# A change to a kernel

A Trainium2 kernel in raw Bass. Each change is traced through the code before it is run; then its result is given, and at the end why.

## The inputs

The reference program's inputs, by name, type and shape:

~~~text
x: float32 [8, 256, 512]
ctx_1024: float32 [8, 256, 256]
fside_BxSx2_0: float32 [8, 256, 2]
g_xattn: float32 [2]
g_ffn: float32 [2]
L0_xattn_Wq: float32 [512, 512]
L0_xattn_Wkv: float32 [256, 1024]
L0_xattn_Wout: float32 [512, 512]
L0_xattn_bout: float32 [512]
L0_ffn_w_gate: float32 [16, 512]
L0_ffn_wg: float32 [16, 512, 352]
L0_ffn_wu: float32 [16, 512, 352]
L0_ffn_wd: float32 [16, 352, 512]
L0_ffn_sg: float32 [512, 704]
L0_ffn_su: float32 [512, 704]
L0_ffn_sd: float32 [704, 512]
L1_xattn_Wq: float32 [512, 512]
L1_xattn_bq: float32 [512]
L1_xattn_Wk: float32 [256, 512]
L1_xattn_bk: float32 [512]
L1_xattn_Wv: float32 [256, 512]
L1_xattn_bv: float32 [512]
L1_xattn_Wkv_dca: float32 [256, 1024]
L1_xattn_bkv_dca: float32 [1024]
L1_xattn_qn_w: float32 [32]
L1_xattn_qn_b: float32 [32]
L1_xattn_kn_w: float32 [32]
L1_xattn_kn_b: float32 [32]
L1_xattn_kn_dca_w: float32 [32]
L1_xattn_kn_dca_b: float32 [32]
L1_xattn_Wo: float32 [512, 512]
L1_xattn_bo: float32 [512]
L1_ffn_gate_w: float32 [8, 512]
L1_ffn_W: float32 [512, 512]
L1_ffn_atoms: float32 [64, 4096]
L1_ffn_expert_atom_weights: float32 [8, 64]
L1_ffn_importance: float32 [8, 4096]
L1_ffn_mask_idx: int32 [4096]
~~~

## The kernel

This version passes the check below. Parts that the changes do not touch are left out, as marked.

~~~python
from contextlib import ExitStack
import numpy as np
import concourse.bass as bass
from concourse import mybir
F32 = mybir.dt.float32
F32R = mybir.dt.float32r
BF16 = mybir.dt.bfloat16
I32 = mybir.dt.int32
U32 = mybir.dt.uint32
ALU = mybir.AluOpType
ACT = mybir.ActivationFunctionType
AX = mybir.AxisListType
P = 128
D = 512
KD = D // P
CD = 256
KC = CD // P
B = 8
S = 256
T = B * S
NT = T // P
BT = S // P
# ... lines 23 to 32 left out
    def __init__(self, filled, freed, items, before=0):
        assert items % len(filled) == 0 and before % len(filled) == 0
        self.before = before // len(filled)
        self.filled, self.freed, self.k, self.per = filled, freed, len(filled), items // len(filled)
# ... lines 37 to 49 left out
    def sem(name):
        taken.append(nc.alloc_semaphore(prefix + name))
        return taken[-1]
    return sem
def r32(ap):
    return ap.bitcast(F32)
# ... lines 56 to 67 left out
        eng.scalar_tensor_tensor(out=y, in0=a, scalar=1.5, in1=y, op0=ALU.add, op1=ALU.mult).then_inc(sem, c.inc())
def layer_norm_scales(eng, sem, c, x, st, w, out, tiles=slice(0, NT)):
# ... lines 70 to 73 left out
def layer_norm_scalars(eng, sem, c, st, w, out, tiles=slice(0, NT)):
# ... lines 75 to 80 left out
    eng.scalar_tensor_tensor(out=w[1], in0=w[1], scalar=0.25, in1=w[1],
                             op0=ALU.mult, op1=ALU.mult).then_inc(sem, c.inc())
    eng.wait_ge(sem, c.now)
    eng.scalar_tensor_tensor(out=w[0], in0=w[0], scalar=1.0 / D, in1=w[1],
                             op0=ALU.mult, op1=ALU.add).then_inc(sem, c.inc())
# ... lines 86 to 90 left out
    eng.scalar_tensor_tensor(out=out[:, :, 1], in0=w[2], scalar=-0.5, in1=w[3],
                             op0=ALU.mult, op1=ALU.mult).then_inc(sem, c.inc())
# ... lines 93 to 98 left out
        self.I = wg.shape[2]
# ... lines 100 to 127 left out
        sem = semaphores(nc, ctx, "su_")
# ... lines 129 to 145 left out
def split_weights(nc, name, parts, raw, sync, vector, gpsimd, scalar=None):
    with ExitStack() as ctx:
        sem = semaphores(nc, ctx, name)
# ... lines 149 to 190 left out
    sb = lambda name, shape, dt=F32: ctx.enter_context(nc.sbuf_tensor(name, shape, dt))
# ... lines 192 to 195 left out
    sem = semaphores(nc, ctx, "rt_")
# ... lines 197 to 217 left out
        eng.scalar_tensor_tensor(out=A, in0=U, scalar=-HI, in1=A, op0=ALU.mult, op1=ALU.add).then_inc(vdone, c.inc())
        eng.wait_ge(vdone, c.now)
        eng.scalar_tensor_tensor(out=A, in0=U, scalar=-LO, in1=A, op0=ALU.mult, op1=ALU.add).then_inc(vdone, c.inc())
# ... lines 221 to 238 left out
def rope_attention(nc, core, ctx_d, pos, Wq, Wkv, Wout, bout, gate, add_column, columns_added, split):
    H, HD = 32, 16
    R = 2 * HD
    PAIRS = H // 2
# ... lines 243 to 248 left out
    NP_, NPT = 4, 10
    NW_ = 3
# ... lines 251 to 257 stand in the diff
                31: (("O1", 0, 2),), 32: (("O1", 2, 4),)}
# ... lines 259 to 265 stand in the diff
    LOW_AT = {-11: 0, -10: 1, -7: 2, -6: 3}
    COLUMN_AT = {3: 0, 7: 1, 11: 2, 15: 3}
    SPLIT_AT, NRAW, NHIGH = -6, 4, 3
# ... lines 269 to 286 left out
    with ExitStack() as ctx:
        sb = lambda name, shape, dt=F32: ctx.enter_context(nc.sbuf_tensor("a_" + name, shape, dt))
        sem = semaphores(nc, ctx, "a_")
        wq, wkv, wo = sb("wq", [P, KD, D]), sb("wkv", [P, KC, 2 * D]), sb("wo", [P, KD, D])
        CS = sb("cs", [P, NT, 2, 2 * 8])
# ... lines 292 to 298 stand in the diff
        hlq, hlk = sb("hlq", [P, 2, H, 2, HD]), sb("hlk", [P, 2, H, 2, HD])
        qT, qS, kT = [sb(n, [P, QUADS, S], F32R) for n in ("qT", "qS", "kT")]
        V = [sb(f"V{i}", [P, BT, PAIRS * VW]) for i in range(2)]
        nm = sb("nm", [P, 4, 2, BT])
        den, rec = sb("den", [P, H, BT]), sb("rec", [P, H, BT])
        Pr = sb("P", [P, NP_, BT, S])
        PT = sb("PT", [P, NPT, BT, S])
        recw, recT = sb("recw", [P, 2, BT, OH, HD]), sb("recT", [P, 2, S])
        aT = [sb(f"aT{i}", [P, NO, S]) for i in range(2)]
        W = [ctx.enter_context(nc.psum_tensor(f"a_W{i}", [P, 512], F32)) for i in range(NW_)]
# ... lines 309 to 315 left out
        ctx_loaded, xn_ready = sem("ctx_loaded"), sem("xn_ready")
# ... lines 317 to 331 left out
        def bank(it):
            return W[number[it] % NW_]
        def filled(eng, it):
            eng.wait_ge(Wf, number[it] + 1)
        def freed(it):
            return We[number[it] % NW_], 1
        def is_freed(eng, it):
            eng.wait_ge(We[number[it] % NW_], number[it] // NW_ + 1)
# ... lines 340 to 361 left out
        @block.sync
# ... lines 363 to 371 stand in the diff
                quads = slice(QUADS // 2 * i, QUADS // 2 * (i + 1))
                for r in range(0, P, HD):
                    src = r + HD if r % R == 0 else r - HD
                    eng.dma_start(r32(qS[r:r + HD, quads, :]), r32(qT[src:src + HD, quads, :])).then_inc(swapped[i], 16)
# ... lines 376 to 385 left out
            def keep_piece(i):
# ... lines 387 to 390 left out
                eng.dma_start(split.parts[s, 0, 0:n, c:c + k * m],
                              r32(phigh[0:n, i % NHIGH, 0:k * m])).then_inc(phigh_out[i % NHIGH], 16)
# ... lines 393 to 400 left out
            eng.wait_ge(bias_set, 3)
# ... lines 402 to 408 stand in the diff
                        exchange(b, "ab".index(n[-1]))
                keep_piece(s - SPLIT_AT - 1)
                load_piece(s - SPLIT_AT + 2)
            for i in range(NRAW):
                eng.wait_ge(plow_out[i], 16 * ((split.count - 1 - i) // NRAW + 1))
            for i in range(NHIGH):
                eng.wait_ge(phigh_out[i], 16 * ((split.count - 1 - i) // NHIGH + 1))
        @block.gpsimd
        def _(eng):
# ... lines 418 to 437 left out
            def split_piece(i):
# ... lines 439 to 441 left out
                raw, high = praw[0:n, i % NRAW, :], phigh[0:n, i % NHIGH, :]
# ... lines 443 to 559 left out
        def _(eng):
# ... lines 561 to 569 left out
            def turned_back(g):
                eng.wait_ge(turned[1], g + 1)
                until_weighted(eng, g)
                eng.activation(PT[:, (2 * g + 1) % NPT, :, :].rearrange("p t s -> p (t s)"), T_[1][:, :],
                               ACT.Copy).then_inc(pt_done[1], 1)
            def turned_denominators(n):
# ... lines 576 to 588 stand in the diff
                if b:
                    filled(eng, (b - 1, "Q1"))
                eng.activation(xT[:, :, t * P:(t + 1) * P], bank((b, n))[:, :].rearrange("p (k n) -> p k n", k=KD),
                               ACT.Copy).then_inc(*freed((b, n)))
            def high_part(b, n):
# ... lines 594 to 596 left out
                eng.activation(part(n, 0).bitcast(F32R), as_part(rot[:, n % 2, :]), ACT.Copy).then_inc(hi_done, 1)
            def unit(b, n):
                filled(eng, (b, n))
                until_scored(eng, b, "ab".index(n[-1]))
                eng.activation(unit_target(n), bank((b, n))[:, :].rearrange("p (g n) -> p g n", g=QUADS // 2),
                               ACT.Copy).then_inc(*freed((b, n)))
            def values(b, n):
                filled(eng, (b, n))
                ge(eng, weighted_done, NO * (b - 1))
                eng.activation(V[b % 2][:, int(n[1]), :].rearrange("p (a c e) -> p a c e", c=3, e=HD)[:, :, 0:3:2, :],
                               bank((b, n))[:, :].rearrange("p (a c e) -> p a c e", c=2, e=HD),
                               ACT.Copy).then_inc(*freed((b, n)))
            sines(eng)
            eng.wait_ge(consts, 3)
            for s in range(FIRST, LAST):
# ... lines 612 to 618 left out
# ... lines 619 to 626 stand in the diff
# ... lines 627 to 630 left out
        def _(eng):
            def free(it):
                ge(eng, We[number[it] % NW_], number[it] // NW_)
            def turn(it, srcs):
                free(it)
                at = 0
                for s_ in srcs:
                    m = eng.transpose(bank(it)[:, at:at + P], s_, core.ident[:, :])
                    at += P
                m.then_inc(Wf, 1)
            def product(it, terms, i, j, with_bias=False):
# ... lines 642 to 647 left out
                if last and with_bias:
                    eng.wait_ge(bias_set, 3)
                    eng.wait_ge(bias_in, 16)
                    m = eng.matmul(bank(it)[:, :], ones[:, :], bias[:, :], start=False, stop=True)
                if last:
                    m.then_inc(Wf, 1)
# ... lines 654 to 662 stand in the diff
                    turn(it, [xn[:, t, tok(k)] for k in range(KD)])
                if n[0] == "Q":
                    t = int(n[1])
                    is_freed(eng, (b, f"X{t}"))
                    eng.wait_ge(wq_ready, 1)
# ... lines 668 to 674 stand in the diff
                    i, q0 = ROTATED.index(n[0:2]), QUADS // 2 * "ab".index(n[-1])
                    eng.wait_ge(lo_done, 4 * b + i + 1)
                    hl = (hlq if n[0] == "q" else hlk)[:, i // 2]
                    turn(it, [hl[:, 4 * q:4 * q + 4, :, :].rearrange("p h s e -> p (h s e)")
# ... lines 679 to 740 left out
def chosen_part(eng, sem, c, p, n, tri, gt, eq):
    a = p.unsqueeze(2).to_broadcast([P, p.shape[1], n, n])
    b = p.unsqueeze(3).to_broadcast([P, p.shape[1], n, n])
# ... lines 744 to 746 left out
# ... lines 747 to 753 stand in the diff
    BLOCK = P
    DENSE = SHARED * NT
    NR = (T * K + E * (BLOCK - 1)) // BLOCK
    NU = DENSE + NR
    REGION = T
    PADS = E * REGION
    GE = I + E
    GATE, UP, DOWN = KD * GE, KD * I, J * D
    RAW = GATE + UP + DOWN
    NW = 3
    GT = 4
# ... lines 765 to 776 left out
    NRAW, NHIGH, NLOW = 3, 4, 2
# ... lines 778 to 788 left out
    core.xn_rows, core.y_rows = xn_rows, y_rows
    slots = nc.dram_tensor("b_slots", [PADS + BLOCK, 2], F32, kind="Internal").ap()
    with ExitStack() as ctx:
        sb = lambda n, shape, dt=F32: ctx.enter_context(nc.sbuf_tensor("b_" + n, shape, dt))
        sem = semaphores(nc, ctx, "b_")
        sems = lambda n, k=2: [sem(f"{n}{c}") for c in range(k)]
        wh, wl = sb("wh", [P, NW, RAW], F32R), sb("wl", [P, NW, RAW], F32R)
        xg = sb("xg", [P, XR, D])
        xh, xl = sb("xh", [P, 2, KD, P], F32R), sb("xl", [P, 2, KD, P], F32R)
        silu, act = sb("silu", [P, 2, I]), sb("act", [P, 2, J * P])
        ah, al = sb("ah", [P, 2, J * P], F32R), sb("al", [P, 2, J * P], F32R)
# ... lines 800 to 806 stand in the diff
# ... lines 807 to 829 left out
        R = ctx.enter_context(nc.psum_tensor("b_R", [P, 512], F32))
# ... lines 831 to 834 left out
        counts = R[:, 0:GT * E]
# ... lines 836 to 842 stand in the diff
            sem(n) for n in ("cleared", "zero_set", "empty_set", "rows_cleared", "slots_cleared")]
        consts = sem("consts")
        xn_ready, turned, x_hi, x_lo = sem("xn_ready"), sem("turned"), sem("x_hi"), sem("x_lo")
# ... lines 846 to 879 left out
        def _(eng):
            def weights(s):
# ... lines 882 to 892 left out
                for i, w in enumerate((wh, wl)):
# ... lines 894 to 898 left out
                    eng.dma_start(r[0:TAIL, GATE + UP + 2 * D:RAW],
                                  p_[0:TAIL, 2 * KD * I + 2 * D:]).then_inc(rest_in[s % NW], 16)
# ... lines 901 to 914 left out
            def entries(r):
# ... lines 916 to 922 stand in the diff
            eng.dma_start(y_rows[T:T + BLOCK, :], zero[:, :]).then_inc(rows_cleared, 16)
# ... lines 924 to 929 left out
            for u in range(-4, DENSE + 1):
                if u + 4 < NT:
                    v = u + 4
                    eng.wait_ge(xn_ready, v + 1)
# ... lines 934 to 1051 left out
        def _(eng):
# ... lines 1053 to 1135 left out
            def turn_plan():
                eng.wait_ge(plan_ready, 1)
# ... lines 1138 to 1147 stand in the diff
                if 0 <= u + 1 < NU:
# ... lines 1149 to 1160 left out
        def _(eng):
# ... lines 1162 to 1190 left out
            def map_high(i):
                eng.wait_ge(mraw_in[i % NRAW], 16 * (i // NRAW + 1))
                ge(eng, mhigh_out[i % NHIGH], 16 * (i // NHIGH))
                eng.activation(mhigh[:, i % NHIGH], mraw[:, i % NRAW, :].rearrange("p (r e) -> p e r", e=ME),
                               ACT.Copy).then_inc(mhigh_done, 1)
            def keep_map(i):
# ... lines 1197 to 1199 left out
                eng.dma_start(core.maps[0, k, :, c],
                              r32(mhigh[:, i % NHIGH]).rearrange("p e r -> p (e r)")).then_inc(mhigh_out[i % NHIGH], 16)
                eng.dma_start(core.maps[1, k, :, c],
                              mlow[:, i % NLOW].rearrange("p e r -> p (e r)")).then_inc(mlow_out[i % NLOW], 16)
# ... lines 1204 to 1212 stand in the diff
                if u + 2 < NT or SECOND <= u + 2 < NU:
# ... lines 1214 to 1223 left out
                if u == 22:
                    eng.wait_ge(plan_turned, 1)
                    eng.activation(plan_i[:, :, :].rearrange("o a n -> o (a n)"), R[0:1, 0:4 * P],
                                   ACT.Copy).then_inc(plan_known, 1)
# ... lines 1228 to 1236 left out
        def _(eng):
            c = Count()
            bc = lambda a: a.unsqueeze(2).to_broadcast([P, GT, E])
            def normed(v):
# ... lines 1241 to 1243 left out
                eng.tensor_scalar(xg[:, row(v), :], core.X[:, v, :], lnsc[:, v, 0:1], lnsc[:, v, 1:2],
                                  ALU.mult, ALU.add).then_inc(xn_ready, 1)
# ... lines 1246 to 1252 stand in the diff
                eng.wait_ge(x_hi, turns(v))
                if v >= KEPT:
                    ge(eng, up_done, v - 1)
                eng.tensor_tensor(low.rearrange("p k n -> p (k n)"), XT[:, :],
                                  r32(high).rearrange("p k n -> p (k n)"), ALU.subtract).then_inc(x_lo, 1)
            def acts_low(v):
                eng.wait_ge(a_hi, v + 1)
                ge(eng, y_done, v - 1)
                eng.tensor_tensor(al[:, v % 2, :], AT[:, 0:J * P], r32(ah[:, v % 2, :]), ALU.subtract).then_inc(a_lo, 1)
            def map_low(i):
# ... lines 1263 to 1265 left out
                eng.tensor_tensor(mlow[:, i % NLOW], mraw[:, i % NRAW, :].rearrange("p (r e) -> p e r", e=ME),
                                  r32(mhigh[:, i % NHIGH]), ALU.subtract).then_inc(mlow_done, 1)
# ... lines 1268 to 1452 left out
def normed_attention(nc, core, weights, ctx_d, bq, bk, bv, bkv_dca, qn_w, qn_b, kn_w, kn_b,
                     kn_dca_w, kn_dca_b, bo_d, gate):
    H, HD = 16, 32
    DCA = 16
    MAIN = S - DCA
    MT = MAIN - P
    R = 64
    PAIRS = H // 2
    HALF = PAIRS // 2
# ... lines 1462 to 1464 left out
    NP_, NPT = 6, 6
# ... lines 1466 to 1481 stand in the diff
    SQUARED_AT = {-15: 0, -14: 1, -13: 2, -12: 3}
# ... lines 1483 to 1502 left out
    with ExitStack() as ctx:
        sb = lambda name, shape, dt=F32: ctx.enter_context(nc.sbuf_tensor("c_" + name, shape, dt))
        sem = semaphores(nc, ctx, "c_")
        wq, wo = weights[:, 0:4, :], weights[:, 12:16, :]
        wkv, wdc = [weights[:, i:i + 4, :].rearrange("p (k s) d -> p k (s d)", k=KC) for i in (4, 8)]
# ... lines 1508 to 1510 left out
        main_row = sb("main_row", [4, BT + 1, P])
# ... lines 1512 to 1518 stand in the diff
        cen, sq = sb("cen", [P, 4, D]), sb("sq", [P, 2, D])
# ... lines 1520 to 1522 left out
        q4, k4 = [sb(n, [P, 2, PAIRS, S], F32R) for n in ("q4", "k4")]
        dca = weights[:, 8:10, :]
# ... lines 1525 to 1527 left out
        Pr = sb("P", [P, NP_, BT, S])
# ... lines 1529 to 1535 stand in the diff
        SC = [ctx.enter_context(nc.psum_tensor(f"c_SC{i}", [P, 512], F32)) for i in range(2)]
        T = [ctx.enter_context(nc.psum_tensor(f"c_T{i}", [P, 512], F32)) for i in range(2)]
        O = ctx.enter_context(nc.psum_tensor("c_O", [P, 512], F32))
        cleared, rows_in, ln_in = [sem(n) for n in ("cleared", "rows_in", "ln_in")]
# ... lines 1540 to 1546 stand in the diff
        pseq, hi_done, lo_done = sem("pseq"), sem("hi_done"), sem("lo_done")
        copied = {n: sem(f"copied_{n}") for n in "qk"}
        dctx_in, dca_k_in, dca_v_in = [sem(n) for n in ("dctx_in", "dca_k_in", "dca_v_in")]
# ... lines 1550 to 1556 left out
        core.x_rows = nc.dram_tensor("c_x_rows", [NT * P, D], F32, kind="Internal").ap()
        block = ctx.enter_context(nc.Block())
        X = core.Xa
        def bank(it):
            return W[number[it] % NW_]
        def filled(eng, it):
            eng.wait_ge(Wf, number[it] + 1)
        def freed(it):
            return We[number[it] % NW_], 1
        def is_freed(eng, it):
            eng.wait_ge(We[number[it] % NW_], number[it] // NW_ + 1)
# ... lines 1568 to 1588 left out
# ... lines 1589 to 1598 stand in the diff
                for t in range(BT):
                    is_freed(eng, (b, f"O{t}"))
                eng.dma_start(core.x_rows[b * S:(b + 1) * S, :].rearrange("(t p) d -> p t d", p=P),
                              X[:, BT * b:BT * (b + 1), :]).then_inc(x_kept, 16)
            def spread_out(b, n, i):
# ... lines 1604 to 1607 left out
                for j in range(2 if (b, n, i) != (0, "k", 0) else 1):
                    if n == "q":
                        for r in (0, R):
                            eng.dma_start(r32(q4[r:r + R, j, pairs, :]),
                                          r32(qT[R * j:R * (j + 1), :, :])).then_inc(copied["q"], 16)
                    else:
                        for r in range(0, P, HD):
                            src = R * j + (HD if r >= R else 0)
                            eng.dma_start(r32(k4[r:r + HD, j, pairs, :]),
                                          r32(kT[src:src + HD, :, :])).then_inc(copied["k"], 16)
            def dca_keys(b):
                ge(eng, lo_done, 4 * (b - 1) + 3)
                is_freed(eng, (0, "E"))
                eng.dma_start(cen[MT:P, 2, :], dca[DCA * b:DCA * (b + 1), 0, :]).then_inc(dca_k_in, 16)
            def dca_values(b):
                ge(eng, weighted_done, NQ * (b - 1))
                is_freed(eng, (0, "F"))
                eng.dma_start(V[b % 2][MT:P, 1, :], dca[DCA * b:DCA * (b + 1), 1, :]).then_inc(dca_v_in, 16)
# ... lines 1626 to 1632 stand in the diff
# ... lines 1633 to 1645 left out
            for i, (v, d) in enumerate(((kn_w, kn_dca_w), (kn_b, kn_dca_b))):
                eng.dma_start(lnc[0:MT, 2, i, :], v.partition_broadcast(MT)).then_inc(ln_in, 16)
# ... lines 1648 to 1654 stand in the diff
                        dca_keys(b)
                    if n == "V1":
                        dca_values(b)
                    if n[0:2] in ("q1", "k0"):
                        spread_out(b, n[0], "ab".index(n[-1]))
# ... lines 1660 to 1662 left out
            eng.wait_ge(x_kept, 16 * (B // 2))
# ... lines 1664 to 1886 left out
        def _(eng):
# ... lines 1888 to 1901 left out
            def turned_back(g):
                eng.wait_ge(turned[1], g + 1)
                ge(eng, weighted_done, (g - NPT // 2) // 2 + 1)
                eng.activation(PT[:, (2 * g + 1) % NPT, :, :].rearrange("p t s -> p (t s)"), T[1][:, :],
                               ACT.Copy).then_inc(pt_done[1], 1)
            def turned_denominators(n):
# ... lines 1908 to 1927 stand in the diff
                if b:
                    filled(eng, (b - 1, "Q1"))
                eng.activation(xT[:, :, t * P:(t + 1) * P], bank((b, n))[:, :].rearrange("p (k n) -> p k n", k=KD),
                               ACT.Copy).then_inc(*freed((b, n)))
            def deviations(b, n):
# ... lines 1933 to 1936 left out
                eng.activation(cen[0:rows, i, :], bank((b, n))[0:rows, :], ACT.Copy).then_inc(cen_done, 1)
# ... lines 1938 to 1950 left out
            def second_keys():
                for t in range(BT):
                    is_freed(eng, (0, f"k{t}a"))
                for r in range(0, P, HD):
                    src = R + (HD if r >= R else 0)
                    eng.dma_start(r32(k4[r:r + HD, 1, 0:HALF, :]), r32(kT[src:src + HD, :, :])).then_inc(copied["k"], 16)
            def values(b, n):
# ... lines 1958 to 1960 left out
                eng.activation(V[b % 2][0:rows, int(n[1]), :], bank((b, n))[0:rows, :],
                               ACT.Copy).then_inc(*freed((b, n)))
            for s in range(FIRST, LAST):
# ... lines 1964 to 1970 left out
# ... lines 1971 to 1979 stand in the diff
# ... lines 1980 to 1988 left out
        def _(eng):
            def free(it):
                ge(eng, We[number[it] % NW_], number[it] // NW_)
            def turn(it, srcs):
                free(it)
                at = 0
                for s_ in srcs:
                    m = eng.transpose(bank(it)[:, at:at + P], s_, core.ident[:, :])
                    at += P
                m.then_inc(Wf, 1)
            def product(it, terms, tile, kind):
# ... lines 2000 to 2005 left out
                eng.matmul(bank(it)[:, :], flags[:, tile, :], bias[:, kind, :], start=False, stop=True).then_inc(Wf, 1)
            def side(k, i):
                return wkv[:, k, :].rearrange("p (h s e) -> p s h e", s=2, e=HD)[:, i]
# ... lines 2009 to 2017 stand in the diff
                    turn(it, [xn[:, t, tok(k)] for k in range(KD)])
                if n[0] == "Q":
# ... lines 2020 to 2035 stand in the diff
                    eng.wait_ge(lo_done, 4 * b + i + 1)
                    turn(it, [hlq[:, i, 2 * p:2 * p + 2, :, :].rearrange("p h s e -> p (h s e)")
# ... lines 2038 to 2100 left out
    eng.indirect_dma_start(out=table, out_offset=bass.IndirectOffsetOnAxis(ap=core.place_rows[:, c:c + 1], axis=0),
                           in_=core.place_sums[:, c, :], in_offset=None, compute_op=ALU.add).then_inc(scattered, 16)
def scatter_tables(nc, core, x, W, atoms, eaw, importance, mask_idx, table):
    E, A = eaw.shape
    NS = mask_idx.shape[0]
    C = NS // P
    H = D
    NP = 3
    NW = 512
    with ExitStack() as ctx:
        sb = lambda n, shape, dt=F32: ctx.enter_context(nc.sbuf_tensor("st_" + n, shape, dt))
        sem = semaphores(nc, ctx, "st_")
# ... lines 2113 to 2246 left out
        def _(eng):
# ... lines 2248 to 2276 left out
            for a in range(C):
                o = acc[a // HALF][:, (a % HALF) * W_:(a % HALF + 1) * W_]
# ... lines 2279 to 2285 stand in the diff
    REGION = T
    PADS = E * REGION
    GT = 4
# ... lines 2289 to 2291 left out
    C = 3
# ... lines 2293 to 2302 left out
    with ExitStack() as ctx:
        sb = lambda n, shape, dt=F32: ctx.enter_context(nc.sbuf_tensor("d_" + n, shape, dt))
        sem = semaphores(nc, ctx, "d_")
# ... lines 2306 to 2312 left out
        xn, xg = core.X[:, 0:XR, :], core.X[:, XR:XR + RING, :]
# ... lines 2314 to 2320 stand in the diff
        gt, eq = sb("gt", [P, GT, E, E], BF16), sb("eq", [P, GT, E, E], BF16)
        mask = sb("mask", [P, NT, E], BF16)
        before, s8 = sb("before", [P, NG, E], BF16), sb("s8", [P, E])
# ... lines 2324 to 2342 left out
        R = ctx.enter_context(nc.psum_tensor("d_R", [P, 512], F32))
# ... lines 2344 to 2350 stand in the diff
        xn_kept = [sem(f"xn_kept{i}") for i in range(XR)]
# ... lines 2352 to 2379 left out
        def _(eng):
            def entries(r):
# ... lines 2382 to 2388 stand in the diff
            eng.dma_start(slots[PADS:PADS + SPARE * BLOCK, :].rearrange("(p r) c -> p (r c)", p=SPARE),
                          spare[:, :, :].rearrange("p r c -> p (r c)")).then_inc(slots_cleared, 16)
            for t in range(NT):
                eng.wait_ge(xn_ready, t + 1)
# ... lines 2393 to 2402 left out
            eng.wait_ge(ent_sent, 16 * NT * K)
# ... lines 2404 to 2474 left out
        def _(eng):
            def turn_tokens(t):
                eng.wait_ge(xn_ready, t + 1)
                ge(eng, copied, t - 1)
                for k in range(KD):
# ... lines 2480 to 2486 stand in the diff
                    m = eng.matmul(LGT[:, :], gwT[:, k, :], xT[:, g % 2, k, :], start=(k == 0), stop=(k == KD - 1))
# ... lines 2488 to 2521 left out
            def maps(r):
# ... lines 2523 to 2530 left out
                eng.wait_ge(rows_low, r + 1)
# ... lines 2532 to 2541 stand in the diff
                logits(g)
# ... lines 2543 to 2554 left out
            eng.wait_ge(maps_in, 16 * 2 * KD)
# ... lines 2556 to 2560 left out
        def _(eng):
            def tokens_copied(t):
# ... lines 2563 to 2565 left out
                eng.activation(xT[:, g % 2, :, t % GT * P:(t % GT + 1) * P],
                               XT[t % 2][:, :].rearrange("p (k n) -> p k n", k=KD), ACT.Copy).then_inc(copied, 1)
            def logits_copied(g):
                eng.wait_ge(lg_done, g + 1)
                ge(eng, lg_turned, g - 1)
                eng.activation(lgT[:, g % 2, :], LGT[:, :], ACT.Copy).then_inc(lg_copied, 1)
# ... lines 2572 to 2574 left out
            def rows_high_(r):
                eng.wait_ge(rows_turned, r + 1)
# ... lines 2577 to 2584 stand in the diff
# ... lines 2585 to 2590 left out
            eng.activation(plan_i[:, :, :].rearrange("o a n -> o (a n)"), R[0:1, 0:128], ACT.Copy).then_inc(plan_known, 1)
# ... lines 2592 to 2741 left out
def program(nc, x, ctx_1024, fside_BxSx2_0, g_xattn, g_ffn, *args):
    attn0, ffn0, attn1, ffn1, out = args[0:4], args[4:11], args[11:27], args[27:33], args[33]
    gate_w, W, atoms, atom_weights, importance, mask_idx = ffn1
    core = Core()
    core.maps = nc.dram_tensor("maps", [2, KD, P, D * atom_weights.shape[0]], F32, kind="Internal").ap()
    table = nc.dram_tensor("table", [D * D + mask_idx.shape[0], atom_weights.shape[0]], F32, kind="Internal").ap()
    with ExitStack() as ctx:
        core.X = ctx.enter_context(nc.sbuf_tensor("X", [P, NT, D], F32))
        core.X_at = nc.sbuf_base - 4 * NT * D
        core.ident = ctx.enter_context(nc.sbuf_tensor("ident", [P, P], F32))
        core.gates = ctx.enter_context(nc.sbuf_tensor("gates", [P, 4], F32))
        core.st = ctx.enter_context(nc.sbuf_tensor("st", [P, NT, 6], F32))
        core.lnsc = ctx.enter_context(nc.sbuf_tensor("lnsc", [P, NT, 2], F32))
        setup(nc, core, g_xattn, g_ffn)
        with ExitStack() as c2:
# ... lines 2757 to 2761 left out
            split = Split(nc, *ffn0[1:])
# ... lines 2763 to 2767 left out
        core.Xa = ctx.enter_context(nc.sbuf_tensor("Xa", [P, NT, D], F32))
        core.Xa_at = nc.sbuf_base - 4 * NT * D
        normed_attention(nc, core, core.X, ctx_1024, bq, bk, bv, bkv_dca, *norms, bo, core.gates[:, 1:2])
        routed_maps(nc, core, gate_w, table, out)
_INS = ["x", "ctx_1024", "fside_BxSx2_0", "g_xattn", "g_ffn"] \
# ... lines 2773 to 2776 left out
    + ["L1_ffn_" + n for n in ("gate_w", "W", "atoms", "expert_atom_weights", "importance", "mask_idx")]
def kernel(**inputs):
    import concourse.bacc as _bacc
    from concourse.bass_utils import run_bass_kernel_spmd as _run
# ... lines 2781 to 2787 stand in the diff
# ... lines 2788 to 2790 left out
~~~

## The check

Each version is built for the chip and then run in the instruction-level simulator with its race detector on. The run must end, and the outputs must be finite and agree with the reference within bounds. A version can fail by a data race, a semaphore race, a deadlock, NaN or inf, wrong values, a read of memory that it has not written, or a refusal by the build. The simulator fills memory that was never written with NaN and refuses most reads of bytes that still belong to an earlier tile.

## Change 1, to the kernel above

~~~diff
--- before.py
+++ after.py
@@ -251,7 +251,7 @@
     VW = 3 * HD
     SCALE = 1.0 / HD ** 0.5
     END = B * PAIRS
-    ITEMS_AT = {-15: ("X0",), -14: (("Q0", 0, 2),), -13: (("Q0", 2, 4), "C"), -12: ("X1", "K0"), -11: (("Q1", 0, 1),),
+    ITEMS_AT = {-15: ("X0",), -14: (("Q0", 0, 2),), -13: (("Q0", 2, 4),), -12: ("X1", "K0"), -11: (("Q1", 0, 1),),
                 -10: (("Q1", 1, 3),), -9: (("Q1", 3, 4), ("K1", 0, 1)), -8: (("K1", 1, 2), "q0a"), -7: ("k0a",),
                 -6: ("V0",), -5: ("q1a", "V1"), -4: ("k1a",), -2: ("q0b",), -1: ("q1b",), 0: ("k0b",),
                 2: ("k1b",), 28: (("O0", 0, 1),), 29: (("O0", 1, 2),), 30: (("O0", 2, 4),),
@@ -259,7 +259,7 @@
     LAST_AT = {19: ("O0",), 20: ("O1",)}
     TERMS = {"Q": KD, "K": KC, "V": KC, "O": KD}
     FIRST, LAST = -21, END + 5
-    TOKENS = -21
+    TOKENS, CONTEXT = -21, -20
     ROTATED = ("q0", "k0", "q1", "k1")
     ROTATE_AT = {-13: 0, -12: 1, -9: 2, -8: 3}
     HIGH_AT = {-12: 0, -11: 1, -8: 2, -7: 3}
@@ -292,7 +292,6 @@
         lnsc, llw = sb("lnsc", [P, NT, 2]), sb("llw", [P, 5, NT])
         brow, blow, bias = sb("brow", [1, D]), sb("blow", [1, D], F32R), sb("bias", [2, D], F32R)
         one, ones = sb("one", [2, P]), sb("ones", [2, P], F32R)
-        ctxb = sb("ctx", [P, BT, CD])
         xn = sb("xn", [P, BT, D])
         xT, cT = sb("xT", [P, KD, S]), sb("cT", [P, KC, S])
         rot, tmp = sb("rot", [P, 2, D]), sb("tmp", [P, 2, D])
@@ -363,9 +362,8 @@
         def _(eng):
             def context(b):
                 if b:
-                    filled(eng, (b - 1, "C"))
-                for t in range(BT):
-                    eng.dma_start(ctxb[:, t, :], ctx_d[b, t * P:(t + 1) * P, :]).then_inc(ctx_loaded, 16)
+                    filled(eng, (b - 1, "V1"))
+                eng.dma_start(cT[:, :, :], ctx_d[b].rearrange("(k p) n -> p k n", p=P)).then_inc(ctx_loaded, 16)
             def exchange(b, i):
                 for t in range(BT):
                     is_freed(eng, (b, f"q{t}" + "ab"[i]))
@@ -402,7 +400,7 @@
             eng.dma_start(r32(bias[1:2, :]), r32(blow[:, :])).then_inc(bias_in, 16)
             for s in range(FIRST, LAST):
                 for b in range(1, B):
-                    if s - PAIRS * b == TOKENS:
+                    if s - PAIRS * b == CONTEXT:
                         context(b)
                 for b, n in items(s):
                     if n[0:2] == "q1":
@@ -576,13 +574,6 @@
                 eng.wait_ge(weighted_done, n + 1)
                 ge(eng, att_ready, n - 1)
                 eng.activation(recT[:, n % 2, :], O[:, S:2 * S], ACT.Copy).then_inc(rec_turned, 1)
-            def turned_context(b):
-                filled(eng, (b, "C"))
-                if b:
-                    filled(eng, (b - 1, "V1"))
-                eng.activation(cT[:, :, :].rearrange("p k (t n) -> p t k n", t=BT),
-                               bank((b, "C"))[:, :].rearrange("p (t k n) -> p t k n", t=BT, k=KC),
-                               ACT.Copy).then_inc(*freed((b, "C")))
             def turned_tokens_(b, n):
                 t = int(n[1])
                 filled(eng, (b, n))
@@ -619,8 +610,6 @@
                 for b, n in items(s):
                     if n[0] in "qk" and by_scalar(n):
                         unit(b, n)
-                    if n == "C":
-                        turned_context(b)
                     if n[0] == "X":
                         turned_tokens_(b, n)
                     if n[0] == "V":
@@ -654,9 +643,6 @@
             def item(b, n, i0, i1):
                 it = (b, n)
                 tok = lambda t: slice(t * P, (t + 1) * P)
-                if n == "C":
-                    eng.wait_ge(ctx_loaded, (b + 1) * 32)
-                    turn(it, [ctxb[:, t, tok(k)] for t in range(BT) for k in range(KC)])
                 if n[0] == "X":
                     t = int(n[1])
                     eng.wait_ge(xn_ready, BT * b + t + 1)
@@ -668,7 +654,7 @@
                     product(it, [(xT[:, k, tok(t)], wq[:, k, :]) for k in range(KD)], i0, i1)
                 if n[0] in "KV":
                     t, i = int(n[1]), "KV".index(n[0])
-                    is_freed(eng, (b, "C"))
+                    eng.wait_ge(ctx_loaded, 16 * (b + 1))
                     eng.wait_ge(wkv_in, 16)
                     product(it, [(cT[:, k, tok(t)], wkv[:, k, i * D:(i + 1) * D]) for k in range(KC)], i0, i1)
                 if n[0] in "qk":
@@ -747,7 +733,7 @@
     eng.tensor_tensor(eq, eq, tri.unsqueeze(1).to_broadcast([P, p.shape[1], n, n]), ALU.mult).then_inc(sem, c.inc())
     eng.tensor_tensor(gt, a, b, ALU.is_gt).then_inc(sem, c.inc())
 def expert_ffn(nc, core, w_gate, split, gate, Wq, Wk, Wv, Wkv_dca, Wo, table):
-    E, K, I = w_gate.shape[0], 4, split.I
+    E, K, I = w_gate.shape[1], 4, split.I
     J = 3
     TAIL = I - 2 * P
     SHARED = 2
@@ -800,7 +786,7 @@
         ysb = sb("ysb", [P, RING, D])
         entry = sb("entry", [P, NR, 2])
         lnsc, lw = core.lnsc, sb("lw", [P, 5, NT])
-        gw = sb("gw", [E, D])
+        gw = sb("gw", [P, KD, E])
         zero, empty = sb("zero", [P, D]), sb("empty", [P, BLOCK, 2])
         mraw, mhigh = sb("mraw", [P, NRAW, MROWS * ME]), sb("mhigh", [P, NHIGH, ME, MROWS], F32R)
         mlow = zero[:, :].rearrange("p (i e r) -> p i e r", i=NLOW, e=ME)
@@ -836,7 +822,7 @@
         totals = R[:, GT * E:GT * E + E]
         xn_kept, x_in, x_got = sems("xn_kept", XR), sems("x_in", XR), sems("x_got", XR)
         gate_in, rest_in, routed_in = sems("gate_in", NW), sems("rest_in", NW), sem("routed_in")
-        gw_in, gw_turned, gw_ready = sem("gw_in"), sem("gw_turned"), sem("gw_ready")
+        gw_in, gw_ready = sem("gw_in"), sem("gw_ready")
         mraw_in, mhigh_out, mlow_out = sems("mraw_in", NRAW), sems("mhigh_out", NHIGH), sems("mlow_out", NLOW)
         mhigh_done, mlow_done = sem("mhigh_done"), sem("mlow_done")
         cleared, zero_set, empty_set, rows_cleared, slots_cleared = [
@@ -916,7 +902,7 @@
                 ge(eng, entry_in[r % ENT], 16 * (r // ENT))
                 at = eng.value_load(plan_i[0:1, 2, r:r + 1], min_val=0, max_val=PADS)
                 eng.dma_start(entry[:, r, :], slots[bass.ds(at, BLOCK), :]).then_inc(entry_in[r % ENT], 16)
-            eng.dma_start(gw[:, :], w_gate).then_inc(gw_in, 16)
+            eng.dma_start(gw[:, :, :], w_gate.rearrange("(k p) e -> p k e", p=P)).then_inc(gw_in, 16)
             weights(0)
             eng.wait_ge(zero_set, 1)
             eng.dma_start(xn_rows[T:T + BLOCK, :], zero[:, :]).then_inc(rows_cleared, 16)
@@ -1138,10 +1124,6 @@
                 for i in range(4):
                     m = eng.transpose(R[0:1, i * P:(i + 1) * P], plan[:, i:i + 1], core.ident[:, :])
                 m.then_inc(plan_turned, 1)
-            eng.wait_ge(gw_in, 16)
-            for k in range(KD):
-                m = eng.transpose(R[:, k * E:(k + 1) * E], gw[:, k * P:(k + 1) * P], core.ident[0:E, 0:E])
-            m.then_inc(gw_turned, 1)
             for u in range(-2, NU):
                 if u + 2 < NT or SECOND <= u + 2 < NU:
                     turn_tokens(u + 2)
@@ -1204,9 +1186,9 @@
                 load_map(i + NRAW)
             for i in range(NRAW):
                 load_map(i)
-            eng.wait_ge(gw_turned, 1)
-            eng.activation(wh[:, 0, 0:GATE].rearrange("p (k n) -> p k n", k=KD)[:, :, I:GE],
-                           R[:, 0:KD * E].rearrange("p (k n) -> p k n", k=KD), ACT.Copy).then_inc(gw_ready, 1)
+            eng.wait_ge(gw_in, 16)
+            eng.activation(wh[:, 0, 0:GATE].rearrange("p (k n) -> p k n", k=KD)[:, :, I:GE], gw[:, :, :],
+                           ACT.Copy).then_inc(gw_ready, 1)
             for u in range(-2, NU + 1):
                 if u - 1 >= DENSE:
                     copy_out(u - 1)
@@ -1246,7 +1228,7 @@
             def router_low():
                 eng.wait_ge(gw_ready, 1)
                 pads = lambda w: w[:, 0, 0:GATE].rearrange("p (k n) -> p k n", k=KD)[:, :, I:GE]
-                eng.tensor_tensor(pads(wl), R[:, 0:KD * E].rearrange("p (k n) -> p k n", k=KD), r32(pads(wh)),
+                eng.tensor_tensor(pads(wl), gw[:, :, :], r32(pads(wh)),
                                   ALU.subtract).then_inc(gw_ready, 1)
             def tokens_low(v):
                 high, low = token_parts(v)
@@ -1466,16 +1448,16 @@
     NW_ = 3
     SCALE = 1.0 / HD ** 0.5
     END = B * PAIRS
-    ITEMS_AT = {-17: ("C", "X0", "X1"), -16: ("Q0",), -15: ("Q1",), -14: ("K1",), -13: ("K0",),
+    ITEMS_AT = {-17: ("X0", "X1"), -16: ("Q0",), -15: ("Q1",), -14: ("K1",), -13: ("K0",),
                 -6: ("q0a", "q1a"), -5: ("k1a",), -4: ("k0a", "V1"), -2: ("q0b", "q1b"),
                 -1: ("k1b", "V0"), 0: ("k0b",), 13: ("O0",), 14: ("O1",)}
     LAST_AT = {11: ("O0",), 12: ("O1",)}
-    DCA_AT = {-17: ("D",), -16: ("E",), -15: ("F",)}
+    DCA_AT = {-16: ("E",), -15: ("F",)}
     DCA_TILE = 2
-    EARLIER = {(0, "k1a"): 1, (0, "k0a"): 1, (1, "C"): 3, (1, "X0"): 3, (1, "X1"): 3}
+    EARLIER = {(0, "k1a"): 1, (0, "k0a"): 1, (1, "X0"): 3, (1, "X1"): 3}
     COPIES = {"q": 4, "k": 8}
     FIRST, LAST = -20, END + 5
-    TOKENS, SPREAD = -20, -11
+    TOKENS, CONTEXT, SPREAD = -20, -16, -11
     SECOND_CONTEXT, SECOND_TOKENS = -16, -11
     STATS_AT, SCALES = {-14: 4, -13: 8, -6: 12}, -6
     NORMED = ("q0", "q1", "k1", "k0")
@@ -1512,7 +1494,6 @@
         flags = sb("flags", [P, BT + 1, P], F32R)
         low_row, second_row, sign = [sb(n, [4, 1]) for n in ("low_row", "second_row", "sign")]
         lnc = sb("lnc", [P, 3, 2, HD])
-        ctxb = sb("ctx", [P, BT, CD])
         xn = sb("xn", [P, BT, D])
         xT = sb("xT", [P, KD, S])
         cT = [sb(f"cT{i}", [P, KC, S]) for i in range(2)]
@@ -1529,7 +1510,7 @@
         PT = sb("PT", [P, NPT, BT, S])
         brow = PT[0:4, 0:4, :, :].rearrange("p k t s -> p k (t s)")
         bhigh = Pr[0:4, 0:4, :, :].rearrange("p k t s -> p k (t s)")
-        dctx, dcT = PT[:, 4, 0, 0:CD], PT[:, 5, 0, 0:KC * P].rearrange("p (k n) -> p k n", k=KC)
+        dcT = PT[:, 5, 0, 0:KC * P].rearrange("p (k n) -> p k n", k=KC)
         recw, recT = sb("recw", [P, 2, BT, QH, HD]), sb("recT", [P, 2, S])
         aT = [sb(f"aT{i}", [P, NQ, S]) for i in range(2)]
         W = [ctx.enter_context(nc.psum_tensor(f"c_W{i}", [P, 512], F32)) for i in range(NW_)]
@@ -1540,7 +1521,7 @@
         x_first, x_second, x_rest, bias_set = [sem(n) for n in ("x_first", "x_second", "x_rest", "bias_set")]
         consts, vseq = sem("consts"), sem("vseq")
         first_scales, all_scales = [sem(n) for n in ("first_scales", "all_scales")]
-        ctx_loaded, xn_ready = sem("ctx_loaded"), sem("xn_ready")
+        ctx_loaded, xn_ready = [sem(f"ctx_loaded{i}") for i in range(2)], sem("xn_ready")
         Wf, We = sem("W_filled"), [sem(f"W_free{i}") for i in range(NW_)]
         cen_done, sq_done, ss_done, spread, scaled = [
             sem(n) for n in ("cen_done", "sq_done", "ss_done", "spread", "scaled")]
@@ -1589,10 +1570,9 @@
         @block.sync
         def _(eng):
             def context(b):
-                if b:
-                    filled(eng, (b - 1, "C"))
-                for t in range(BT):
-                    eng.dma_start(ctxb[:, t, :], ctx_d[b, t * P:(t + 1) * P, :]).then_inc(ctx_loaded, 16)
+                if b >= 2:
+                    filled(eng, (b - 2, "V0"))
+                eng.dma_start(cT[b % 2][:, :, :], ctx_d[b].rearrange("(k p) n -> p k n", p=P)).then_inc(ctx_loaded[b % 2], 16)
             def kept(b):
                 return core.y_rows[b * S:(b + 1) * S, :].rearrange("(t p) d -> p t d", p=P)
             def keep_sums(b):
@@ -1626,7 +1606,8 @@
             eng.dma_start(X[:, 0:BT, :], kept(0)).then_inc(x_first, 16)
             context(0)
             for b in range(B):
-                eng.dma_start(dctx[DCA * b:DCA * (b + 1), :], ctx_d[b, MAIN:S, :]).then_inc(dctx_in, 16)
+                eng.dma_start(dcT[:, :, DCA * b:DCA * (b + 1)],
+                              ctx_d[b, :, MAIN:S].rearrange("(k p) n -> p k n", p=P)).then_inc(dctx_in, 16)
             eng.wait_ge(cleared, 1)
             pieces = [(0, bq, 0), (0, bo_d, 3), (2, bkv_dca[0:D], 1), (2, bkv_dca[D:2 * D], 2)]
             for r, src, kind in pieces:
@@ -1648,7 +1629,7 @@
                 eng.dma_start(lnc[MT:P, 2, i, :], d.partition_broadcast(DCA)).then_inc(ln_in, 16)
             for s in range(FIRST, LAST):
                 for b in range(B):
-                    if b and s == (SECOND_CONTEXT if b == 1 else PAIRS * b + TOKENS):
+                    if b and s == (SECOND_CONTEXT if b == 1 else PAIRS * b + CONTEXT):
                         context(b)
                 for b, n in items(s):
                     if n == "K1":
@@ -1908,20 +1889,9 @@
                 eng.wait_ge(weighted_done, n + 1)
                 ge(eng, att_ready, n - 1)
                 eng.activation(recT[:, n % 2, :], O[:, S:2 * S], ACT.Copy).then_inc(rec_turned, 1)
-            def turned_context(b):
-                filled(eng, (b, "C"))
-                if b >= 2:
-                    filled(eng, (b - 2, "V0"))
-                eng.activation(cT[b % 2][:, :, :].rearrange("p k (t n) -> p t k n", t=BT),
-                               bank((b, "C"))[:, :].rearrange("p (t k n) -> p t k n", t=BT, k=KC),
-                               ACT.Copy).then_inc(*freed((b, "C")))
             def dca_rows(n):
                 filled(eng, (0, n))
-                if n == "D":
-                    eng.activation(dcT, bank((0, n))[:, 0:KC * P].rearrange("p (k n) -> p k n", k=KC),
-                                   ACT.Copy).then_inc(*freed((0, n)))
-                else:
-                    eng.activation(dca[:, "EF".index(n), :], bank((0, n))[:, :], ACT.Copy).then_inc(*freed((0, n)))
+                eng.activation(dca[:, "EF".index(n), :], bank((0, n))[:, :], ACT.Copy).then_inc(*freed((0, n)))
             def turned_tokens_(b, n):
                 t = int(n[1])
                 filled(eng, (b, n))
@@ -1971,9 +1941,7 @@
                 for b, n in items(s):
                     if n[0] in "qk" and by_scalar(n):
                         unit(b, n)
-                    if n == "C":
-                        turned_context(b)
-                    if n[0] in "DEF":
+                    if n[0] in "EF":
                         dca_rows(n)
                     if n[0] == "X":
                         turned_tokens_(b, n)
@@ -2009,9 +1977,6 @@
             def item(b, n):
                 it = (b, n)
                 tok = lambda t: slice(t * P, (t + 1) * P)
-                if n == "C":
-                    eng.wait_ge(ctx_loaded, (b + 1) * 32)
-                    turn(it, [ctxb[:, t, tok(k)] for t in range(BT) for k in range(KC)])
                 if n[0] == "X":
                     t = int(n[1])
                     eng.wait_ge(xn_ready, BT * b + t + 1)
@@ -2020,16 +1985,13 @@
                     t = int(n[1])
                     is_freed(eng, (b, f"X{t}"))
                     product(it, [(xT[:, k, tok(t)], wq[:, k, :]) for k in range(KD)], 0, 0)
-                if n == "D":
-                    eng.wait_ge(dctx_in, 16 * B)
-                    turn(it, [dctx[:, tok(k)] for k in range(KC)])
                 if n[0] in "EF":
                     i = "EF".index(n)
-                    is_freed(eng, (0, "D"))
+                    eng.wait_ge(dctx_in, 16 * B)
                     product(it, [(dcT[:, k, :], wdc[:, k, i * D:(i + 1) * D]) for k in range(KC)], DCA_TILE, 1 + i)
                 if n[0] in "KV":
                     t, i = int(n[1]), "KV".index(n[0])
-                    is_freed(eng, (b, "C"))
+                    eng.wait_ge(ctx_loaded[b % 2], 16 * (b // 2 + 1))
                     product(it, [(cT[b % 2][:, k, tok(t)], side(k, i)) for k in range(KC)], t, 1 + i)
                 if n[0] == "q":
                     i, p0 = NORMED.index(n[0:2]), HALF * "ab".index(n[-1])
@@ -2279,7 +2241,7 @@
                 m = eng.matmul(o, eq[:, a, :], parts[:, a, :, :].rearrange("p q e -> p (q e)"), start=True, stop=True)
             m.then_inc(summed, 1)
 def routed_maps(nc, core, gate_w, table, out):
-    E, K = gate_w.shape[0], 2
+    E, K = gate_w.shape[1], 2
     BLOCK = P
     NR = (T * K + E * (BLOCK - 1)) // BLOCK
     SPARE = NR - T * K // BLOCK + 1
@@ -2314,7 +2276,7 @@
         xs = sb("xs", [P, 2, D])
         xT = sb("xT", [P, 2, KD, GT * P])
         unit_parts = shared("unit_parts", [P, 2, 2, KD, P], F32R, nc.sbuf_base - 4 * 2 * KD * GT * P)
-        raw, gwT, lgT = sb("raw", [E, D]), sb("gwT", [P, KD, E]), sb("lgT", [E, 2, GT * P])
+        gwT, lgT = sb("gwT", [P, KD, E]), sb("lgT", [E, 2, GT * P])
         p, ex, rank = sb("p", [P, GT, E]), sb("ex", [P, GT, E]), sb("rank", [P, GT, E])
         m1, s1 = sb("m1", [P, GT]), sb("s1", [P, GT])
         tri = sb("tri", [P, E, E])
@@ -2344,7 +2306,7 @@
         Y = [ctx.enter_context(nc.psum_tensor(f"d_Y{i}", [P, D], F32)) for i in range(2)]
         counts = R[:, 0:GT * E]
         totals = R[:, GT * E:GT * E + E]
-        gw_in, gw_turned, gw_ready, maps_in = [sem(n) for n in ("gw_in", "gw_turned", "gw_ready", "maps_in")]
+        gw_in, maps_in = sem("gw_in"), sem("maps_in")
         empty_set, slots_cleared, consts, vseq = [sem(n) for n in ("empty_set", "slots_cleared", "consts", "vseq")]
         xn_ready, turned, copied, lg_done, lg_copied, lg_turned = [
             sem(n) for n in ("xn_ready", "turned", "copied", "lg_done", "lg_copied", "lg_turned")]
@@ -2382,7 +2344,7 @@
                 ge(eng, entry_in[r % ENT], 16 * (r // ENT))
                 at = eng.value_load(plan_i[0:1, 1, r:r + 1], min_val=0, max_val=PADS + (SPARE - 1) * BLOCK)
                 eng.dma_start(entry[:, r, :], slots[bass.ds(at, BLOCK), :]).then_inc(entry_in[r % ENT], 16)
-            eng.dma_start(raw[:, :], gate_w).then_inc(gw_in, 16)
+            eng.dma_start(gwT[:, :, :], gate_w.rearrange("(k p) e -> p k e", p=P)).then_inc(gw_in, 16)
             eng.wait_ge(empty_set, 6)
             eng.dma_start(slots[0:PADS, :].rearrange("(p r) c -> p (r c)", p=P),
                           empty[:, :, :].rearrange("p r c -> p (r c)")).then_inc(slots_cleared, 16)
@@ -2480,7 +2442,7 @@
                     m = eng.transpose(XT[t % 2][:, k * P:(k + 1) * P], xn[:, t % XR, k * P:(k + 1) * P], core.ident[:, :])
                 m.then_inc(turned, 1)
             def logits(g):
-                eng.wait_ge(gw_ready, 1)
+                eng.wait_ge(gw_in, 16)
                 eng.wait_ge(copied, GT * (g + 1))
                 ge(eng, lg_copied, g)
                 for k in range(KD):
@@ -2532,10 +2494,6 @@
                 for k in range(KD):
                     m = eng.matmul(y, low(r)[:, k, :], of_expert(Mh[:, k]), start=False, stop=(k == KD - 1))
                 m.then_inc(y_done, 1)
-            eng.wait_ge(gw_in, 16)
-            for k in range(KD):
-                m = eng.transpose(R[:, k * E:(k + 1) * E], raw[:, k * P:(k + 1) * P], core.ident[0:E, 0:E])
-            m.then_inc(gw_turned, 1)
             for t in range(GT):
                 turn_tokens(t)
             for g in range(NG):
@@ -2577,8 +2535,6 @@
                 ge(eng, y_done, r - 1)
                 eng.activation(high(r), XT[r % 2][:, :].rearrange("p (k n) -> p k n", k=KD),
                                ACT.Copy).then_inc(rows_high, 1)
-            eng.wait_ge(gw_turned, 1)
-            eng.activation(gwT[:, :, :].rearrange("p k e -> p (k e)"), R[:, 0:KD * E], ACT.Copy).then_inc(gw_ready, 1)
             for t in range(GT):
                 tokens_copied(t)
             for g in range(NG):
@@ -2781,7 +2737,12 @@
     nc = _bacc.Bacc("TRN2", target_bir_lowering=False, num_devices=1)
     arrays, args = {}, []
     for name in _INS:
-        a = np.ascontiguousarray(inputs[name])
+        a = np.asarray(inputs[name])
+        if name == "ctx_1024":
+            a = a.transpose(0, 2, 1)
+        if name in ("L0_ffn_w_gate", "L1_ffn_gate_w"):
+            a = a.T
+        a = np.ascontiguousarray(a)
         arrays[f"in_{name}"] = a
         args.append(nc.dram_tensor(f"in_{name}", a.shape, mybir.dt.from_np(a.dtype), kind="ExternalInput").ap())
     out = nc.dram_tensor("out", (B, S, D), F32, kind="ExternalOutput").ap()
~~~

### Trace

1. The hunks in order.
- rope `ITEMS_AT` loses "C" at -13; `CONTEXT = -20` is new.
- `ctxb` goes. `context(b)` becomes one DMA into `cT`, gated on `filled(b-1, "V1")`, `ctx_loaded` +16 per batch.
- ScalarE's `turned_context` and its call go, and so does the PE "C" item. K and V wait `ctx_loaded >= 16*(b+1)`.
- expert_ffn: E from `shape[1]`, `gw` is [P, KD, E], `gw_turned` and the PE transposes into R go. ScalarE and VectorE read `gw`.
- normed: "C" and "D" go, `cT[b % 2]` and `dcT` are filled by DMA, `ctx_loaded` becomes two semaphores.
- routed_maps: `gwT` is filled by DMA; `raw`, `gw_turned`, `gw_ready` and the R round trip go.
- host: `ctx_1024` transposed (0,2,1), both gates transposed.

2. Layout of the context. The host gives `ctx_d` as [B, CD, S] = [8, 256, 256]. `ctx_d[b].rearrange("(k p) n -> p k n", p=P)` is [128, 2, 256], the shape of `cT`. So `cT[p, k, n] = ctx[n, k*128+p]`. The removed copy placed the transpose of `ctxb[:, t, tok(k)]` at `cT[:, k, t*128+n]`: the same value. Since CD equals S, a missing transpose would not show in shapes, but the swap is on the host line for `ctx_1024`. It matches.

3. rope reuse of the single `cT`. Is a reader of batch b-1 still running when the DMA for b is issued? Readers are K0 (-12), K1 (-9, -8), V0 (-6), V1 (-5). V1 is last. `Wf` is raised on the last matmul of each item, and the Trainium skill's TensorE page states that matmuls complete in program order, so V1's count covers the other three. For b=1, V1 of batch 0 is at step -5 and `context(1)` at 16-20=-4. For b=7, steps 91 and 92. K0 of b=1 comes at step 4. Closed.

4. rope semaphore counts. One DMA adds 16. Batch 0 waits 16, batch 3 waits 64, batch 7 waits 128. Could two loads fill one count? The DMA for b is issued only after V1 of b-1 ran, and PE waited 16*b before K0 of b-1. Only one load is in flight, so no mixed count.

5. Does the new sync wait make a cycle? At step 16b-20 sync waits for PE's step 16b-21. Sync's exchange for q1a of b-1 is at 16b-21, hence earlier in its loop. V1's bank is the one three items back, k0a when no other item intervenes, freed by an engine on an earlier unit. Pieces are loaded two steps ahead of the split. Nothing printed that V1 needs sits behind this sync wait.

6. The W ring without C. `number` drives both `bank(it)` and the wait thresholds, so removing an item shifts all of them together. PE's `free` waits for the third previous item, which after the removal is the same or an older one: a weaker requirement. C had one fill and one freed increment, and both go. X still has `filled(b-1, "Q1")` for `xT`. The construction of `number` is left out; the printed uses are consistent.

7. normed `cT` double buffer. Order is K1 (-14), K0 (-13), V1 (-4), V0 (-1), so V0 is last. `context(b)` for b>=2 waits V0 of b-2. b=2: V0 of 0 at step -1, context at step 0, K1 of 2 at step 2. b=7: V0 of 5 at 39, context at 40, K1 at 42. b=1 loads the untouched `cT1` at -16. Waits by parity: b=0 and b=1 want 16, b=2 wants 32, b=7 wants 64 on `ctx_loaded1`. Each semaphore has one load in flight, since b's load follows V0 of b-2, which followed its own wait. Could sync stall on V0? Its bank is freed by a unit of step -2 or so, whose spread comes earlier in the sync loop. Closed.

8. DCA path. `dcT` is PT slot 5, [128, 2, 128]. Eight DMAs write `dcT[:, :, 16b:16b+16]` from `ctx_d[b, :, 240:256]`, each [128, 2, 16], covering columns 0 to 127. This assumes MAIN = S - DCA = 240, as printed. PE waits `16 * B` = 128, the full sum, so sharing the semaphore is harmless. E waits before reading, and F repeats it. Who overwrites slot 5 later? `turned_back(g)` writes `(2*g+1) % 6`, so g=2, after `turned[1] >= 3`, a PE increment later than E and F. `brow` holds slots 0 to 3 only. Other aliases of slot 5, if any, are in lines left out.

9. E and F also lose `is_freed(0, "D")`. That wait guarded ScalarE's write of `dcT`, which no longer exists. `dca` aliases weights 8 and 9: E reads 8 and 10, F reads 9 and 11, and ScalarE writes 8 after E's fill and 9 after F's. `"EF".index(n)` still receives only E and F.

10. expert_ffn router. `gw[p,k,e] = w_gate[k*128+p, e]` on the transposed gate equals the old R contents. ScalarE waits `gw_in >= 16` and writes pads [128, KD, E] of `wh`; shapes agree with GE - I = E. VectorE waits `gw_ready >= 1`, which follows ScalarE's wait, so its `gw` read is also behind the DMA. Both VectorE inputs begin at partition 0, one quadrant. `gw_ready` still reaches 2. The gw DMA is first on sync, before `weights(0)`, so ScalarE's wait cannot starve.

11. R without the early transposes. Later uses, counts, totals and plan, are written by PE before they are read; removing one earlier writer and its readers removes hazards. `core.ident` was made in the setup, so PE's lost `gw_in` wait did not guard it. The count matmuls' flags are left out.

12. routed_maps. `logits` waits `gw_in >= 16` before `gwT[:, k, :]`, the only printed reader. `unit_parts` takes its address immediately after `xT`, before the changed line, so its alias stays. Both PE and ScalarE lose their half of the R handshake. Space shrinks: `ctxb` (2048 bytes a partition) and `raw` go.

13. Host names. `L1_ffn_gate_w` matches the printed list; the L0 list is left out, and `w_gate` is the parameter's name. E comes from `shape[1]` in both.

14. Weighing. No fault was found. The riskiest new access is sync's DMA into the single rope `cT` under earlier readers; `filled(eng, (b - 1, "V1"))` closes it. The forecast is a pass, with residual risk in left-out aliases of PT and leftover uses of removed names.

Verdict before the run: it passes the check (chance of passing: 86 in 100).

### Result

The version passed the check. It also gave the right result on a Trainium2 chip.

## Why change 1 passed

A near version deadlocked:

~~~text
DeadlockException: Deadlock detected!
simulate(): machine quiescent with 9 timeline(s) still parked — deadlock:
  Core 0: SP waits for PE, PE waits for SP.
  Core 0: SP is stuck at I-31936 (DMACopy, kernel.py:1575): c_W_filled (Sem114) is 37 and must be >= 39. PE I-36947 (Matmult, kernel.py:1964) would add 1, but comes 9 instructions after I-36937, where PE is stuck; 108 more instructions would add to it.
  Core 0: PE is stuck at I-36937 (EventSemaphore, just before kernel.py:2019): c_copied_k (Sem127) is 256 and must be >= 384. SP I-31941 (DMACopy, kernel.py:1596) would add 16, but comes 3 instructions after I-31936, where SP is stuck; 111 more instructions would add to it.
[cut]
~~~

From that version to this one:

~~~diff
--- before.py
+++ after.py
@@ -260,5 +260,5 @@
     TERMS = {"Q": KD, "K": KC, "V": KC, "O": KD}
     FIRST, LAST = -21, END + 5
-    TOKENS = -21
+    TOKENS, CONTEXT = -21, -20
     ROTATED = ("q0", "k0", "q1", "k1")
     ROTATE_AT = {-13: 0, -12: 1, -9: 2, -8: 3}
@@ -401,5 +401,5 @@
             for s in range(FIRST, LAST):
                 for b in range(1, B):
-                    if s - PAIRS * b == TOKENS:
+                    if s - PAIRS * b == CONTEXT:
                         context(b)
                 for b, n in items(s):
@@ -1458,5 +1458,5 @@
     COPIES = {"q": 4, "k": 8}
     FIRST, LAST = -20, END + 5
-    TOKENS, SPREAD = -20, -11
+    TOKENS, CONTEXT, SPREAD = -20, -16, -11
     SECOND_CONTEXT, SECOND_TOKENS = -16, -11
     STATS_AT, SCALES = {-14: 4, -13: 8, -6: 12}, -6
@@ -1630,5 +1630,5 @@
             for s in range(FIRST, LAST):
                 for b in range(B):
-                    if b and s == (SECOND_CONTEXT if b == 1 else PAIRS * b + TOKENS):
+                    if b and s == (SECOND_CONTEXT if b == 1 else PAIRS * b + CONTEXT):
                         context(b)
                 for b, n in items(s):
~~~

The easiest place to break was sync's blocking wait in `normed_attention`. `context(b)` waits `filled(eng, (b - 2, "V0"))` and stands ahead of `spread_out` in the same step of sync's loop. Sync may wait there only if it has already issued every copy of its own that PE needs to reach that V0. This rule follows from the code.

With PAIRS = 8, V0 of b-2 is listed at step 8b-17. `CONTEXT` = -16 puts the load at step 8b-16, so the spreads of steps up to 8b-17 are already issued.

The near version used `TOKENS` = -20, step 8b-20. For b=3 that is step 4, while V0 of batch 1 is at step 7. `k0a` of batch 1 is also at step 4, after `context(3)`.

The message fits. SP waits for `c_W_filled` 39 at a DMACopy, while PE waits for `c_copied_k` 384 at 256. Each key half is 8 copies of 16, or 128, so 384 is the third half: batch 1's `k0a`. That the load is `context(3)` is derived, not named. PE's wait on `c_copied_k` is in lines left out.

In the passing version `context(3)` is at step 8, after the `k0a` spread of step 4. Rope moved likewise; its old -21 alone is not run.

The trace in hindsight. Step 7 decided it: its step numbers (V0 of 0 at -1, context at 0; V0 of 5 at 39, context at 40) recount correctly and are what the near run shows to matter. Its closing reason covers only V0's bank and does not test PE's wait for `c_copied_k`, the other half of the near deadlock. Step 14 ranks the rope `cT` load as riskiest, whereas the run points to the normed loop. Steps 6, 8, 11 and 13 rested partly on left-out lines: `number`, other aliases of PT, the count matmuls' flags and the L0 input name. The pass settles these for the simulator, and the chip gave the right result too.

To carry over. When a load moves to a queue that also issues copies another engine needs, compare the step of its blocking wait with the step of the item it waits for, and check that the copies needed to reach that item are issued earlier on that queue.
